# A change to a kernel

A Trainium2 kernel in raw Bass. Each change is traced through the code before it is run; then its result is given, and at the end why.

## The inputs

From the reference program:

~~~python
kernel_name = 'mk_recurrent_d2_jaxref_r8_03f8a8'
~~~

The reference program's inputs, by name, type and shape:

~~~text
L0_attn_x: float32 [8, 512, 128]
L0_attn_Wz: float32 [128, 128]
L0_attn_bz: float32 [128]
L0_attn_Wx: float32 [128, 128]
L0_attn_bx: float32 [128]
L0_attn_WB: float32 [128, 16]
L0_attn_bB: float32 [16]
L0_attn_WC: float32 [128, 16]
L0_attn_bC: float32 [16]
L0_attn_Wdt: float32 [128, 128]
L0_attn_bdt: float32 [128]
L0_attn_A_log: float32 [128, 16]
L0_attn_Wout: float32 [128, 128]
L0_attn_bout: float32 [128]
L0_ffn_router_w: float32 [8, 128]
L0_ffn_w1_w: float32 [8, 512, 128]
L0_ffn_w1_b: float32 [8, 512]
L0_ffn_w2_w: float32 [8, 128, 512]
L0_ffn_w2_b: float32 [8, 128]
L0_ffn_wg_w: float32 [8, 512, 128]
L0_ffn_wg_b: float32 [8, 512]
L1_attn_WQ: float32 [128, 128]
L1_attn_WK: float32 [128, 128]
L1_attn_WV: float32 [128, 128]
L1_ffn_w_ln1: float32 [128]
L1_ffn_Wq: float32 [128, 1024]
L1_ffn_Wkva: float32 [128, 48]
L1_ffn_Wkvb: float32 [16, 512]
L1_ffn_Wo: float32 [1024, 128]
L1_ffn_w_ln2: float32 [128]
L1_ffn_Wgate: float32 [128, 8]
L1_ffn_expert_bias: float32 [8]
L1_ffn_Wg: float32 [8, 128, 64]
L1_ffn_Wu: float32 [8, 128, 64]
L1_ffn_Wd: float32 [8, 64, 128]
L1_ffn_sWg: float32 [1, 128, 64]
L1_ffn_sWu: float32 [1, 128, 64]
L1_ffn_sWd: float32 [1, 64, 128]
~~~

## The kernel

This version passes the check below. Parts that the changes do not touch are left out, as marked.

~~~python
from contextlib import ExitStack
import numpy as np
import concourse.bass as bass
from concourse import mybir
ALU = mybir.AluOpType
ACT = mybir.ActivationFunctionType
AX = mybir.AxisListType.X
F32 = mybir.dt.float32
BF16 = mybir.dt.bfloat16
F32R = mybir.dt.float32r
U32 = mybir.dt.uint32
P = 128
B, L = 8, 512
J = L // P
# ... lines 15 to 21 left out
MT = E * I1 // P
# ... lines 23 to 32 left out
WEIGHTS = [
    ("ident", [P, P]), ("sel_bc", [96, 32]), ("mask", [P, P]), ("mask_t", [P, P]), ("cos", [P, L]), ("sin", [P, L]),
    ("one_row", [P, 1]), ("lower", [P, E * E]), ("sel_den", [P, 4]), ("sel_comb", [3 * E, MT * P]),
# ... lines 36 to 38 left out
    ("before", [P, P]), ("ones", [P, P]), ("steps", [P, T]), ("tiles", [P, NT]),
# ... lines 40 to 42 left out
    ("router1", [P, E]), ("bias1", [P, E]), ("wg1", [P, (MT + 1) * P]), ("wu1", [P, MT * P]), ("wd1", [P, (MT + 1) * P]),
# ... lines 44 to 46 left out
LAYER0_ONLY = {"before", "ones", "steps", "tiles", "router0"}
# ... lines 48 to 50 left out
FIRST = ("ident", "router0")
COUNTS = ("before", "ones", "steps", "tiles")
# ... lines 53 to 70 left out
        bank = [ctx.enter_context(nc.psum_tensor(f"bank{i}", [P, 2, L], F32)) for i in range(4)]
        def bk(i):
            return bank[i // 2][:, i % 2, :]
# ... lines 74 to 121 left out
    def link(ins):
        count[0] += 1
        ins.then_inc(sem, 1)
        eng.wait_ge(sem, count[0])
# ... lines 126 to 142 left out
class Scan:
# ... lines 144 to 175 left out
    def take_dt(self, act, b, at):
        af, v, s, c = self.nc.scalar.activation, self.v, self.s, self.c
# ... lines 178 to 183 left out
        af(v["log_dt"][:], v["log_dt"][:], ACT.Exp, scale=-1.0).then_inc(s["sc_exp"], 1)
# ... lines 185 to 187 left out
    def take_z(self, act, b, at):
# ... lines 189 to 191 left out
        self.nc.scalar.activation(self.v["z"][:], at, ACT.Tanh, bias=self.half_bz[:], scale=0.5).then_inc(self.s["sc_z"], 1)
    def decay(self, act, b, k, landed=None):
# ... lines 194 to 198 left out
        for j in range(PER):
            state = PER * k + j
            last = self.nc.scalar.activation(self.v["a"][:, n % 2, j, 1:L], self.v["dt"][:, 1:L], ACT.Exp,
                                             scale=self.neg_a[:, state:state + 1])
# ... lines 203 to 252 left out
        to = v["ub"] if k >= 1 else v["y"]
# ... lines 254 to 272 left out
def route(nc, sems_of_stage, bk, c, x, xs, t):
# ... lines 274 to 277 left out
    with ExitStack() as own:
# ... lines 279 to 295 left out
        slot = sb("slot", [P, T, E])
# ... lines 297 to 318 left out
        with nc.Block() as block:
            @block.sync
            def _(sp):
# ... lines 322 to 338 left out
                late = 0
                for name, _ in WEIGHTS:
                    if name in ("wg1", "wu1"):
                        sp.dma_start(c[name][:, 0:MT * P], w[name][:, 0:MT * P]).then_inc(t["late_in"], 16)
                        shared = MT * P + (I1 if name == "wg1" else 0)
                        sp.dma_start(c["wg1"][:, shared:shared + I1], w[name][:, MT * P:MT * P + I1]).then_inc(t["late_in"], 16)
                        late += 2
                    elif name in LATE:
                        load(name, t["late_in"])
                        late += 1
# ... lines 349 to 354 left out
                late += 1
# ... lines 356 to 358 left out
                for b in range(SCANNED, B):
                    sp.wait_ge(s["xnt_ready"], b + 1)
                    sp.dma_start(t["xnt_d"][b], xn_t_all[:, b * L:(b + 1) * L]).then_inc(t["late_in"], 16)
                    late += 1
# ... lines 363 to 368 left out
                for table, name, first_half, second_half in tables:
                    for low in (0, 64):
# ... lines 371 to 373 left out
                        late += 3
                for low in (0, 64):
                    for table, name, half in ((t["cos_q"], "cos", even), (t["sin_q"], "sin", odd)):
                        rows = w[name][half, :].unsqueeze(1).to_broadcast([16, 4, L])
                        sp.dma_start(table[low:low + 64, :], rows).then_inc(t["late_in"], 16)
                        late += 1
                sp.wait_ge(s["rows_out"], 16 * B)
                sp.wait_ge(s["rows16_in"], 64)
                sp.wait_ge(t["late_in"], 16 * late)
            @block.tensor
            def _(pe):
                mm = nc.tensor.matmul
                pe.wait_ge(s["first_in"], 16 * len(FIRST))
                for b in range(B + 1):
                    if b < B:
# ... lines 389 to 391 left out
                        for j in range(J):
                            last = nc.tensor.transpose(bk(b % 4)[:, j * P:(j + 1) * P], rows_all[:, b * J + j, :], c["ident"][:])
# ... lines 394 to 407 left out
                nc.tensor.transpose(bk(3)[:, 0:E * XB // P], bias_rows[:, :],
                                    c["ident"][0:E * XB // P, 0:E * XB // P]).then_inc(s["cols_psum"], 1)
                pe.wait_ge(s["others_in"], 16 * len(OTHERS))
                nc.tensor.transpose(bk(2)[:, 0:P], c["wq1"][:], c["ident"][:])
                nc.tensor.transpose(bk(2)[:, P:2 * P], c["wk1"][:], c["ident"][:]).then_inc(s["weights_psum"], 1)
# ... lines 413 to 444 left out
            def _(act):
                af = nc.scalar.activation
                act.wait_ge(s["eps_ready"], 1)
                for b in range(B + 1):
# ... lines 449 to 451 left out
                    if b >= 1:
                        act.wait_ge(s["xnt_psum"], b)
                        af(xn_t_all[:, (b - 1) * L:b * L], bk((b - 1) % 4), ACT.Copy).then_inc(s["xnt_ready"], 1)
# ... lines 455 to 461 left out
                af(counted[:], bk(5)[:, 0:P], ACT.Copy).then_inc(s["counted_ready"], 1)
                af(lane[:], bk(5)[:, P:P + 1], ACT.Copy).then_inc(s["lane_ready"], 1)
                scan.logarithm(act, 0)
                act.wait_ge(s["cols_psum"], 1)
                af(t["bcol"][:], bk(3)[:, 0:E * XB // P], ACT.Copy).then_inc(s["cols_ready"], 1)
                act.wait_ge(s["weights_psum"], 1)
                af(c["wq1"][:], bk(2)[:, 0:P], ACT.Copy, scale=float(P) ** -0.5)
                af(c["wk1"][:], bk(2)[:, P:2 * P], ACT.Copy).then_inc(s["weights_ready"], 1)
                act.wait_ge(s["latent_psum"], 1)
                latent = bk(1)[:, 0:H * LAT].rearrange("p (t pp par f) -> p t par pp f", t=2, pp=4, par=2)
                for tile in range(2):
                    for par in range(2):
                        last = af(wq_kind[:, 2, tile, 64 * par:64 * par + 64].rearrange("p (f pp) -> p pp f", pp=4),
                                  latent[:, tile, par, :, :], ACT.Copy)
                last.then_inc(s["latent_ready"], 1)
                act.wait_ge(s["both_psum"], 1)
                af(wqk1[:], bk(2)[:, 2 * P:3 * P], ACT.Copy).then_inc(s["both_ready"], 1)
# ... lines 479 to 482 left out
                for n in range(4):
                    last = af(wvo[32 * n:32 * n + LAT, :, :], bk(2)[32 * n:32 * n + LAT, :].rearrange("p (g f) -> p g f", g=4), ACT.Copy)
                last.then_inc(s["values_ready"], 1)
                act.wait_ge(s["lane_ready"], 1)
                for part in range(PARTS):
                    lo, hi = part * T // PARTS, (part + 1) * T // PARTS
                    act.wait_ge(s["tile_ready"], part + 1)
                    for i in range(lo, hi):
                        af(named[:, i, :, 0, :], at_tile[:, i, :, :], ACT.Copy, scale=float(i))
                    af(named[:, lo:hi, :, 1, :], at_tile[:, lo:hi, :, :], ACT.Copy, scale=lane[:]).then_inc(s["named_ready"], 1)
            @block.gpsimd
            def _(pool):
# ... lines 495 to 516 left out
                g_.tensor_copy(t["ident16"][:], c["ident"][:])
# ... lines 518 to 631 left out
def experts0(nc, sems_of_stage, bk, c, xs, ys, t):
# ... lines 633 to 635 left out
    with ExitStack() as own:
# ... lines 637 to 661 left out
        with nc.Block() as block:
# ... lines 663 to 687 left out
            def _(pe):
                mm = nc.tensor.matmul
                def turn_rows(w):
# ... lines 691 to 694 left out
                    for i in range(2):
                        last = nc.tensor.transpose(bk(4)[:, i * P:(i + 1) * P], xrow[:, 2 * w + i, :], c["ident"][:])
# ... lines 697 to 759 left out
            def _(act):
                af = nc.scalar.activation
                def take_rows(w):
# ... lines 763 to 765 left out
                    af(xcol[:, w % 3, :], bk(4)[:, 0:ROWS], ACT.Copy).then_inc(s["xcol_ready"], 1)
                def take_outputs(w):
                    act.wait_ge(s["down_psum"], 2 * (w + 1))
                    af(flat(yrow[:, 2 * w:2 * w + 2, :]), bk(5)[:, 0:ROWS], ACT.Copy).then_inc(s["yrow_ready"], 1)
# ... lines 770 to 789 left out
                def late(m):
                    at = chunk_due(m)
                    return m >= 2 and at is not None and at[1] % 2 == 0
# ... lines 793 to 795 left out
                for m in range(NT + 2):
# ... lines 797 to 800 left out
                    if late(m):
# ... lines 802 to 804 left out
                    if not late(m):
# ... lines 806 to 885 left out
WHEN = dict(
    gather=-27, fetch=-23, weigh_first=-23, combine=-22, silu0=-21, end0=-20, roots=-20, norm=-19, turn_xn=-18, scale=-18, turn_xr=-17,
# ... lines 888 to 890 left out
    heads_a=29, heads_b=30, squares=31, roots2=31, scale2=32, turn2=33, router=35, rank=38, gates_a=38, gates_b=39, ups_a=39, ups_b=40,
    turn_gates=41, gate_hidden=44, down_a=46, down_b=47, final=48, result=49)
# ... lines 893 to 907 left out
ROWS_KEPT = 3
DENS, INVERT, SPREAD, TAKE = 7, 8, 8, 11
def layer1(nc, sems_of_stage, bk, bank, c, x, ys, out, t):
# ... lines 911 to 915 left out
    with ExitStack() as own:
# ... lines 917 to 919 left out
        xn = sb("xn", [P, ROWS_KEPT, J, P])
# ... lines 921 to 929 left out
        srow = sb("srow", [P, 2, J, P])
# ... lines 931 to 948 left out
        x2 = sb("x2", [P, J, P])
        hm = sb("hm", [P, MT + 1, L])
# ... lines 951 to 954 left out
        ahead_bc = (x2[:].rearrange("p j d -> p (j d)"), srow[:, 0, :, :].rearrange("p j d -> p (j d)"))
        q1 = work_a
        xm, xm_t, ffn = work_a, work_b, work_a
        def rows_of(tile):
            return tile[:].rearrange("p (j d) -> p j d", j=J)
        names = ("x_in moe0_ready tanh0_ready grow_ready var_ready rstd_ready rrms_ready xn_ready xnt_psum xnt_ready xr_ready xrt_psum xrt_ready "
# ... lines 961 to 963 left out
                 "att_psum x2_ready ssq_ready rrms2_ready xm_ready xmt_psum xmt_ready logits_psum logits_used shifted exp_ready gates_ready "
                 "gates_psum gates_t_ready gates_out gates_in g1_psum silu1_ready u1_psum hm1_ready hm_ready moe_psum moe_ready tanh_ready "
                 "out_ready stored dve_chain pool_chain moe0_parts tanh0_parts grow_parts pick_ready half0_ready shift_ready "
                 "ahead_in ahead_psum ahead_taken ahead_exp ahead_ln ahead_sum ahead_bc_out ahead_x_out ahead_dt_out x_landed dt_landed")
        s = dict(zip(names.split(), sems_of_stage(" ".join("l1_" + n for n in names.split()), own, taken)))
        max_in = sems_of_stage("l1_max_in0 l1_max_in1", own, taken)
        q_in = sems_of_stage("l1_q_in0 l1_q_in1", own, taken)
        rows_gathered = t["rows_gathered"]
        first_rows = sems_of_stage(" ".join(f"l1_first_rows{j}" for j in range(J)), own, taken)
        key_groups = (((0, 0),), ((1, 0), (3, 3 * P)), ((2, 0),))
        KG = len(key_groups)
        query_groups = (((3, 0),), ((2, 0), (0, 3 * P)), ((1, 0),))
        def due(slot, what):
            b, rest = divmod(slot - WHEN[what], SLOTS)
            return b if rest == 0 and 0 <= b < B else None
        def late(slot, what, by=3):
            b = due(slot - by, what)
            return b if b == B - 2 else b if (b := due(slot, what)) != B - 2 else None
        def hidden_at(b, n):
# ... lines 983 to 988 stand in the diff
            m = 2 * b + tile
            if kind < 2:
                eng.wait_ge(s["rope_ready"], 2 * m + kind + 1)
            else:
                eng.wait_ge(s["lat_ready"], m + 1)
            if m >= 3 and kind == 0:
                eng.wait_ge(s["st_psum"], 12 * (m - 2))
            for par in range(2):
                low = 64 * par + 16 * kind
                eng.dma_start(q_all[low:low + 16, m % 3, :, :].bitcast(F32),
                             query_rows_of[tile][64 * par:64 * par + 64, kind, :]).then_inc(q_in[tile], 16)
        def scan_start(b):
            return SCAN_START + SCAN_STRIDE * NC * (b - SCANNED)
        def scan_due(slot, what):
            for b in range(SCANNED, B):
                after, bank_of = SCAN_PIECES[scan_start(b) % SLOTS][what]
                if slot == scan_start(b) + after and not (b >= AHEAD and what in ONLY_FIRST):
                    return b, bank_of
# ... lines 1007 to 1016 left out
        with nc.Block() as block:
            @block.sync
            def _(sp):
                def fetch_x(b):
                    if b >= 3:
                        sp.wait_ge(s["out_ready"], b - 2)
# ... lines 1023 to 1071 left out
                def store(b):
                    sp.wait_ge(s["out_ready"], b + 1)
                    sp.dma_start(out[b].rearrange("(j p) d -> p j d", p=P), rows_of(ffn)).then_inc(s["stored"], 16)
                fetch_x(0)
                for slot in range(SLOT0, SLOT1):
# ... lines 1077 to 1123 left out
                    if (b := late(slot, "result", 8)) is not None:
# ... lines 1125 to 1127 left out
            def _(pe):
                mm = nc.tensor.matmul
                tr = nc.tensor.transpose
                ident = c["ident"]
                held = {}
                def claim(n, taker, count):
                    if n in held:
                        pe.wait_ge(*held[n])
                    held[n] = (taker, count)
                    return bk(n)
# ... lines 1138 to 1141 left out
                def ahead_entries():
                    pe.wait_ge(s["ahead_in"], 16 * (B - AHEAD))
                    pe.wait_ge(scan.s["sc_rows"], SCANNED)
                    to = claim(7, s["ahead_taken"], 1)
# ... lines 1146 to 1221 left out
                def turn_maxima(quad):
                    pe.wait_ge(s["max_used"], 6 * (quad + 1))
                    to = claim(7, s["nmt_ready"], quad + 1)
                    tr(to[0:4 * J, 0:P], neg_max[:, quad % 2, :, :].rearrange("p h i -> p (h i)"), ident[:]).then_inc(s["nmt_psum"], 1)
                def rows_to_t(to, rows, sem):
                    for j in range(J):
                        last = tr(to[:, j * P:(j + 1) * P], rows[:, j, :], ident[:])
                    last.then_inc(s[sem], 1)
                def queries(b, tile):
                    if b == 0:
                        keep_clock(bk(2), 6 if tile == 0 else 8)
                    pe.wait_ge(s["xrt_ready"], b + 1)
                    for kind in range(2):
                        last = mm(claim(5 + kind, s["rope_used"], 2 * b + tile + 1), wq_kind[:, kind, tile, :], xr_t[:],
                                  start=True, stop=True)
                    last.then_inc(s["rope_psum"], 1)
                def latents(b, tile):
                    mm(claim(6 + tile, s["lat_ready"], 2 * b + tile + 1), wq_kind[:, 2, tile, :], xr_t[:],
                       start=True, stop=True).then_inc(s["lat_psum"], 1)
                def gate_part(b, n, to):
                    taken = (s["silu1_ready"], (MT + 1) * b + n + 1) if n < MT else (s["hm1_ready"], hidden_at(b, MT))
                    mm(claim(to, *taken), c["wg1"][:, n * P:(n + 1) * P], xm_t[:],
                       start=True, stop=True).then_inc(s["g1_psum"], 1)
                def up_part(b, n, to):
                    mm(claim(to, s["hm1_ready"], hidden_at(b, n)), c["wu1"][:, n * P:(n + 1) * P], xm_t[:],
                       start=True, stop=True).then_inc(s["u1_psum"], 1)
# ... lines 1248 to 1254 stand in the diff
                              start=(g == 0 and j == 0), stop=(g == 3 and j == J - 1))
                def last_reciprocals():
                    turned_dens = claim(6, s["den_ready"], 1)
                    wide = claim(7, s["yn_ready"], QUADS)
                    rows = o[:, (QUADS - 1) % HEADS_KEPT, :]
                    pe.wait_ge(s["o_ready"], QUADS)
                    for j in range(J):
                        last = mm(turned_dens[:, 4 * j:4 * j + 4], rows[:, j * P:(j + 1) * P], ident[:, LAT:P:32], start=True, stop=True)
                    last.then_inc(s["den_psum"], 1)
                    pe.wait_ge(s["yn_ready"], QUADS - 2)
                    for j in range(J):
                        for g in range(2):
                            heads_part(bk(2), B - 1, g, j)
                    pe.wait_ge(s["den_ready"], 1)
                    for j in range(J):
                        for h in range(4):
                            last = mm(wide[32 * h:32 * h + 32, j * P:(j + 1) * P], prob[:, j, h:h + 1].to_broadcast([P, 32]), ident[:],
                                      start=True, stop=True)
# ... lines 1273 to 1277 left out
                    last.then_inc(s["att_psum"], 1)
                    down_part(B - 2, 2, bk(5))
                    down_part(B - 2, 3, bk(5)).then_inc(s["moe_psum"], 1)
                def last_experts():
# ... lines 1282 to 1286 left out
                    pe.wait_ge(s["x2_ready"], B)
                    up_part(b, 1, 2)
                    pe.wait_ge(s["gates_ready"], B)
                    for j in range(J):
                        last = tr(bk(3)[0:E, j * P:(j + 1) * P], gates[:, j, :], ident[:])
# ... lines 1292 to 1296 left out
                    for n, to in enumerate((4, 1, 0, 2)):
                        mm(claim(to, s["hm_ready"], B + n), pick_two[:, n * P:(n + 1) * P], gates_t, start=True, stop=True).then_inc(s["wide_psum"], 1)
                def last_down():
                    b = B - 1
                    to = claim(5, s["moe_ready"], B)
                    pe.wait_ge(s["hm1_ready"], (MT + 1) * B)
                    for n in (MT, 0, 1, 2, 3):
                        if n < MT:
                            pe.wait_ge(s["hm_ready"], B + n)
                        for j in range(J):
                            last = mm(to[:, j * P:(j + 1) * P], hm[:, n, j * P:(j + 1) * P], c["wd1"][:, n * P:(n + 1) * P],
                                      start=(n == MT and j == 0), stop=(n == MT - 1 and j == J - 1))
                    last.then_inc(s["moe_psum"], 1)
                scan.project_out(pe, SCANNED - 1, bk(2))
                for slot in range(SLOT0, SLOT1):
# ... lines 1312 to 1323 left out
                    if slot == LAST_SLOT + 1:
                        down_part(B - 2, 1, bk(5))
                        last_reciprocals()
                    if (quad := quad_due(slot, 6 - LEAD)) is not None:
                        turn_maxima(quad)
                    if (at := scan_due(slot, "out")) is not None:
                        scan.project_out(pe, at[0], claim(at[1], scan.s["sc_rows"], at[0] + 1))
                    if (at := scan_due(slot, "z")) is not None:
                        if at[0] >= AHEAD:
                            pe.wait_ge(s["xts_in"], 16 * (at[0] - SCANNED + 1))
                        scan.project("z", claim(at[1], scan.s["sc_z"], at[0] + 1), xn_ts[:])
                    if (at := scan_due(slot, "bc")) is not None:
                        pe.wait_ge(s["xts_in"], 16 * (at[0] - SCANNED + 1))
                        scan.project("bc", claim(at[1], scan.s["sc_bc"], at[0] + 1), xn_ts[:])
                    if (at := scan_due(slot, "dt")) is not None:
                        scan.project("dt", claim(at[1], scan.s["sc_dtr"], at[0] + 1), xn_ts[:])
                    if (at := scan_due(slot, "x")) is not None:
                        scan.project("x", claim(at[1], scan.s["sc_u"], at[0] + 1), xn_ts[:])
                    if (b := due(slot, "heads_a")) is not None and b < B - 1:
                        to = claim(5, s["x2_ready"], b + 1)
                        pe.wait_ge(s["yn_ready"], 4 * b + 3)
# ... lines 1345 to 1350 stand in the diff
                            last = heads_part(bk(5), b, 3, j)
                        last.then_inc(s["att_psum"], 1)
                    if slot == WHEN["ahead"]:
                        ahead_entries()
                        ahead_steps(AHEAD, B - 1)
                    if (b := due(slot, "turn_xn")) is not None:
                        to = claim(7, s["xnt_ready"], b + 1)
                        if b == 0:
                            keep_clock(to, 10)
                        pe.wait_ge(s["xn_ready"], b + 1)
                        rows_to_t(to, xn[:, b % ROWS_KEPT, :, :], "xnt_psum")
                        if b == 0:
                            ahead_steps(B - 1, B)
                    if (b := due(slot, "turn_xr")) is not None:
                        pe.wait_ge(s["xr_ready"], b + 1)
                        rows_to_t(claim(6, s["xrt_ready"], b + 1), xr, "xrt_psum")
                    if (b := due(slot, "turn2")) is not None:
                        to = claim(7, s["xmt_ready"], b + 1)
                        if b == B - 1:
# ... lines 1370 to 1372 left out
                    if (b := due(slot, "key")) is not None:
# ... lines 1374 to 1376 left out
                        mm(claim(5, s["k_used"], b + 1), wk_kind[:, 0, :], xr_t[:], start=True, stop=True)
                        mm(claim(6, s["k_used"], b + 1), wk_kind[:, 1, :], xr_t[:], start=True, stop=True).then_inc(s["k_psum"], 1)
                    if (b := due(slot, "router")) is not None:
                        pe.wait_ge(s["xmt_ready"], b + 1)
                        to = claim(7, s["logits_used"], b + 1)
# ... lines 1382 to 1392 left out
                    if (b := due(slot, "values")) is not None:
                        if b == 0:
                            keep_clock(bk(2), 7)
                        to = claim(5, s["vaug_ready"], b + 1)
# ... lines 1397 to 1414 left out
                    if (b := due(slot, "turn_gates")) is not None and b < B - 1:
                        pe.wait_ge(s["gates_ready"], b + 1)
                        to = claim(6, s["gates_t_ready"], b + 1)
                        tr(to[0:J * E, 0:P], gates[:].rearrange("p j e -> p (j e)"), ident[:]).then_inc(s["gates_psum"], 1)
                    if (b := due(slot, "qk1")) is not None:
                        pe.wait_ge(s["xnt_ready"], b + 1)
                        mm(claim(5, s["qk1_ready"], b + 1), t["wqk1"][:], xn_t[:], start=True, stop=True).then_inc(s["qk1_psum"], 1)
                        to = claim(7, s["v1_ready"], b + 1)
# ... lines 1423 to 1425 left out
                    if (b := due(slot, "scores1")) is not None:
                        pe.wait_ge(s["qk1_ready"], b + 1)
                        for g in range(KG):
                            to = claim(5 + g, s["p1_ready"], 3 * b + g + 1)
# ... lines 1430 to 1434 left out
                    if (b := due(slot, "turn1")) is not None:
                        pe.wait_ge(s["p1_ready"], 3 * b + 3)
                        for g in range(KG):
                            to = claim(5 + g, s["pt_ready"], 3 * b + g + 1)
                            for kt, at in key_groups[g]:
                                for i in range(kt, J):
                                    gi, col = {3: (0, 0), 2: (1, 0), 0: (1, 3 * P), 1: (2, 0)}[i]
                                    last = tr(to[:, at + (i - kt) * P:at + (i - kt + 1) * P], p1[:, gi, col + kt * P:col + (kt + 1) * P], ident[:])
                            last.then_inc(s["pt_psum"], 1)
                    if (b := due(slot, "average1")) is not None:
                        pe.wait_ge(s["pt_ready"], 3 * b + 3)
                        pe.wait_ge(s["v1_ready"], b + 1)
                        to = claim(5, s["srow_ready"], b + 1)
                        for i in range(J):
                            for kt in range(i + 1):
                                gk, col = {0: (0, 0), 1: (1, 0), 3: (1, 3 * P), 2: (2, 0)}[kt]
                                last = mm(to[:, i * P:(i + 1) * P], p1_t[:, gk, col + (i - kt) * P:col + (i - kt + 1) * P], v1[:, kt, :],
                                          start=(kt == 0), stop=(kt == i))
                        last.then_inc(s["av1_psum"], 1)
# ... lines 1454 to 1466 stand in the diff
                        pe.wait_ge(s["hm_ready"], B - 1)
                        down_part(B - 2, 0, to)
            @block.scalar
            def _(act):
                af = nc.scalar.activation
                def exponentials(slot):
                    kg = slot % 6 // 2
                    act.wait_ge(s["st_psum"], slot + 1)
                    if slot >= RING:
                        quad, r = divmod(slot - RING, 6)
                        act.wait_ge(s["av_done"], KG * quad + r // 2 + 1)
                    width = sum(L - kt * P for kt, _ in key_groups[kg])
                    af(probs[:, slot % RING, :, 0:width], bank[1][:, :, 0:width], ACT.Exp, scale=0.125).then_inc(s["p_ready"], 1)
                def take_quad(quad):
                    act.wait_ge(s["av_done"], KG * (quad + 1))
                    if quad >= HEADS_KEPT:
                        act.wait_ge(s["att_psum"], (quad - HEADS_KEPT) // 4 + 1)
                    af(o[:, quad % HEADS_KEPT, :], bk(4), ACT.Copy).then_inc(s["o_ready"], 1)
                def take_maxima(quad):
# ... lines 1486 to 1488 left out
                    af(neg_max_t[:, quad % 2, :], bk(7)[0:4 * J, 0:P], ACT.Copy).then_inc(s["nmt_ready"], 1)
                def latents(b, tile):
# ... lines 1491 to 1496 left out
                    af(query_rows_of[tile][:, 2, :], bk(6 + tile), ACT.Copy).then_inc(s["lat_ready"], 1)
                def silus(b, first, last_n, banks):
                    for n, at in zip(range(first, last_n), banks):
                        act.wait_ge(s["g1_psum"], (MT + 1) * b + n + 1)
                        if n == 0 and b == 0:
                            act.wait_ge(s["ahead_dt_out"], 16 * (B - AHEAD))
                        if n == 0 and b >= 1:
                            act.wait_ge(s["moe_psum"], b)
                        if n < MT:
# ... lines 1506 to 1523 left out
                for slot in range(SLOT0, SLOT1):
# ... lines 1525 to 1546 left out
                    if slot == WHEN["combine"]:
                        for j in range(J):
                            act.wait_ge(s["moe0_parts"], j + 1)
                            af(grow0[:, j, :], expert_out[:, 0, j, :], ACT.Tanh, scale=0.5).then_inc(s["tanh0_parts"], 1)
# ... lines 1551 to 1553 left out
                                take_ahead_x(AHEAD, B - 1)
                    if (b := due(slot, "weigh_first")) is not None and b >= 1:
                        act.wait_ge(rows_gathered, 16 * 2 * J * b)
                        for j in range(J):
                            last = af(expert_out[:, 0, j, :], expert_out[:, 0, j, :], ACT.Copy, scale=t["gate2"][:, 0, b * J + j:b * J + j + 1])
                        last.then_inc(s["half0_ready"], 1)
                    if (at := scan_due(slot, "dt")) is not None:
                        scan.take_dt(act, at[0], bk(at[1]))
                    if (at := scan_due(slot, "log")) is not None:
                        scan.logarithm(act, at[0])
                    if (at := chunk_due(slot, -1)) is not None:
                        scan.decay(act, *at, (s["dt_landed"], 16 * (at[0] - SCANNED)) if at[0] >= AHEAD else None)
                    if slot == WHEN["ahead_exp"]:
                        act.wait_ge(s["ahead_taken"], 9)
                        af(ahead_log, ahead_log, ACT.Exp, scale=-1.0).then_inc(s["ahead_exp"], 1)
                    if slot == WHEN["ahead_ln"]:
                        act.wait_ge(s["ahead_exp"], 1)
                        af(ahead_log, ahead_log, ACT.Ln, bias=1.0).then_inc(s["ahead_ln"], 1)
                        nc.scalar.preload_act_table(ACT.Exp)
# ... lines 1573 to 1578 stand in the diff
                        for j in range(J):
                            last = af(work_b[:, j * P:(j + 1) * P], x2_of(b)[:, j, :], ACT.Square, accum_out=ssq[:, j:j + 1])
                        last.then_inc(s["ssq_ready"], 1)
                    if (b := due(slot, "norm")) is not None and b >= 1:
                        act.wait_ge(s["shift_ready"], b)
                        if b >= ROWS_KEPT:
                            act.wait_ge(s["x2_ready"], b - ROWS_KEPT + 1)
                        for j in range(J):
                            last = af(xn[:, b % ROWS_KEPT, j, :], xt[:, b % 3, j, :], ACT.Identity, scale=rstd[:, j:j + 1], bias=shift[:, j:j + 1])
                        last.then_inc(s["xn_ready"], 1)
                    if (b := due(slot, "scale")) is not None and b >= 1:
                        act.wait_ge(s["xn_ready"], b + 1)
                        act.wait_ge(s["rrms_ready"], b + 1)
                        for j in range(J):
                            last = af(xr[:, j, :], xn[:, b % ROWS_KEPT, j, :], ACT.Copy, scale=rrms[:, j:j + 1])
                        last.then_inc(s["xr_ready"], 1)
                    if (b := due(slot, "scale2")) is not None and b < B - 1:
                        act.wait_ge(s["rrms2_ready"], b + 1)
                        if b >= 1:
                            act.wait_ge(s["stored"], 16 * b)
                        for j in range(J):
                            last = af(xm_of(b)[:, j, :], x2_of(b)[:, j, :], ACT.Copy, scale=rrms2[:, j:j + 1])
                        last.then_inc(s["xm_ready"], 1)
                    if (b := due(slot, "turn_xn")) is not None:
                        act.wait_ge(s["xnt_psum"], b + 1)
                        af(xn_t[:], bk(7), ACT.Copy).then_inc(s["xnt_ready"], 1)
# ... lines 1605 to 1607 left out
                    if (b := due(slot, "turn_xr")) is not None:
                        act.wait_ge(s["xrt_psum"], b + 1)
                        af(xr_t[:], bk(6), ACT.Copy, scale=c["ln1"][:]).then_inc(s["xrt_ready"], 1)
                        if b == 0:
                            take_ahead_dt(AHEAD + 1, B)
                    if (b := due(slot, "turn2")) is not None:
                        act.wait_ge(s["xmt_psum"], b + 1)
                        act.wait_ge(s["ssq_ready"], b + 1)
                        af(xm_t[:], bk(7), ACT.Copy, scale=c["ln2"][:]).then_inc(s["xmt_ready"], 1)
                    if (b := due(slot, "key")) is not None:
                        act.wait_ge(s["kk_ready"], b + 1)
                        af(kr[:, b % 2, :], kk[:, b % 2, :], ACT.Copy).then_inc(s["kr_ready"], 1)
# ... lines 1620 to 1625 left out
                    if (b := due(slot, "values")) is not None:
                        act.wait_ge(s["vaug_psum"], b + 1)
                        af(vaug[:, b % 2, :, 0:LAT], bk(5).rearrange("p (j f) -> p j f", j=J)[:, :, 0:LAT], ACT.Copy).then_inc(s["vaug_ready"], 1)
# ... lines 1629 to 1631 left out
                    if due(slot, "gates_a") == B - 1:
                        silus(B - 1, 0, 5, (7, 5, 6, 4, 1))
                        act.wait_ge(s["gates_psum"], B)
                        af(gates_t, bk(3)[0:E, :], ACT.Copy).then_inc(s["gates_t_ready"], 1)
                    elif (b := due(slot, "gates_a")) is not None:
                        silus(b, 0, 3, (7, 5, 6))
                    if (b := due(slot, "gates_b")) is not None and b < B - 1:
                        silus(b, 3, 5, (7, 5))
                    if (b := due(slot, "turn_gates")) is not None and b < B - 1:
                        act.wait_ge(s["gates_psum"], b + 1)
                        if b >= 1:
                            act.wait_ge(s["gates_out"], 16 * b)
                        af(gates_rows, bk(6)[0:J * E, 0:P], ACT.Copy).then_inc(s["gates_t_ready"], 1)
                    if (b := due(slot, "qk1")) is not None:
                        act.wait_ge(s["qk1_psum"], b + 1)
                        af(q1[:], bk(5), ACT.Copy).then_inc(s["qk1_ready"], 1)
                        act.wait_ge(s["v1_psum"], b + 1)
                        af(v1[:].rearrange("p j d -> p (j d)"), bk(7), ACT.Copy).then_inc(s["v1_ready"], 1)
                    if (b := due(slot, "turn1")) is not None:
                        act.wait_ge(q_in[1], 96 * (b + 1))
                        if b >= 2:
                            act.wait_ge(s["hm_ready"], b - 1)
                        for g in range(KG):
                            width = sum(L - kt * P for kt, _ in key_groups[g])
# ... lines 1656 to 1665 stand in the diff
                g_ = nc.gpsimd
                for slot in range(SLOT0, SLOT1):
                    if slot == LAST_SLOT + 1:
                        pool.wait_ge(s["p_ready"], SLOTS * B)
                        g_.tensor_copy(pick_two.rearrange("e (n w) -> e n w", n=E),
                                       c["ident"][32:32 + E, 32:32 + E].unsqueeze(2).to_broadcast([E, E, 64])).then_inc(s["pick_ready"], 1)
                        pool.wait_ge(s["pick_ready"], 1)
                    if slot == SCAN_START - 7:
                        for k in range(2):
                            for what in range(2):
                                scan.load_rows(pool, SCANNED, k, what)
                    for what, ahead in ((0, 7), (1, 5)):
                        if (at := chunk_due(slot, -ahead)) is not None and at > (SCANNED, 1):
                            if at == (SCANNED, 2) and what == 0:
                                pool.wait_ge(q_in[0], 96)
                            scan.load_rows(pool, *at, what, (s["ahead_bc_out"], 16 * (B - AHEAD)) if at[0] >= AHEAD else None)
                    if (b := due(slot, "gather")) is not None:
                        if b == 1:
                            pool.wait_ge(s["grow_parts"], J)
# ... lines 1685 to 1706 left out
            def _(dve):
# ... lines 1708 to 1757 left out
                def add_heads(b, at):
                    dve.wait_ge(s["att_psum"], b + 1)
                    v.tensor_tensor(x2_of(b), xn[:, b % ROWS_KEPT, :, :], bk(at).rearrange("p (j d) -> p j d", j=J), ALU.add).then_inc(s["x2_ready"], 1)
                def hidden(b, n, at):
                    dve.wait_ge(s["silu1_ready"], (MT + 1) * b + n + 1)
                    if n < MT:
                        dve.wait_ge(s["u1_psum"], MT * b + n + 1)
# ... lines 1765 to 1767 left out
                v.memset(hm[I1:P, MT, :], 0.0)
                scan.finish(dve, SCANNED - 1, bk(2))
                for slot in range(SLOT0, SLOT1):
# ... lines 1771 to 1790 left out
                    if slot == LAST_SLOT + 1:
# ... lines 1792 to 1797 left out
                        add_heads(B - 1, 2)
# ... lines 1799 to 1811 left out
                        dve.wait_ge(rows_gathered, 16 * 2 * J * b)
                        dve.wait_ge(s["half0_ready"], b)
                        for j in range(J):
                            last = v.scalar_tensor_tensor(expert_out[:, 0, j, :], expert_out[:, 1, j, :],
                                                          t["gate2"][:, 1, b * J + j:b * J + j + 1],
                                                          expert_out[:, 0, j, :], ALU.mult, ALU.add)
                        last.then_inc(s["moe0_ready"], 1)
                    if (b := due(slot, "end0")) is not None and b >= 1:
                        dve.wait_ge(s["tanh0_ready"], b)
                        v.scalar_tensor_tensor(grow0[:], grow0[:], 1.0, expert_out[:, 0, :, :], ALU.add, ALU.mult).then_inc(s["grow_ready"], 1)
                        dve.wait_ge(s["grow_ready"], b)
                        dve.wait_ge(scan.s["sc_rows"], b + 1)
                        link(v.scalar_tensor_tensor(grow0[:], t["scan"]["rows"][:, b % 3, :, :], 0.5, grow0[:], ALU.mult, ALU.mult))
                        dve.wait_ge(s["x_in"], 16 * (b + 1))
                        link(v.tensor_tensor(xt[:, b % 3, :, :], xt[:, b % 3, :, :], grow0[:], ALU.add))
                        for j in range(J):
                            last = v.bn_stats(stats[:, j, :], xt[:, b % 3, j, :])
                        link(last)
# ... lines 1830 to 1837 stand in the diff
                            v.scalar_tensor_tensor(shift[:], mv[:, :, 0], -1.0, rstd[:], ALU.mult, ALU.mult).then_inc(s["shift_ready"], 1)
                        else:
                            for j in range(J):
                                last = v.tensor_scalar(xn[:, b, j, :], xt[:, b, j, :], mv[:, j, 0:1], rstd[:, j:j + 1],
                                                       ALU.subtract, ALU.mult)
                            last.then_inc(s["xn_ready"], 1)
                    if (b := due(slot, "scale")) == 0:
                        dve.wait_ge(s["xn_ready"], b + 1)
                        dve.wait_ge(s["rrms_ready"], b + 1)
                        v.tensor_tensor(xr[:], xn[:, b % ROWS_KEPT, :, :], rrms[:].unsqueeze(2).to_broadcast([P, J, P]), ALU.mult).then_inc(s["xr_ready"], 1)
                    if (b := due(slot, "scale2")) == B - 1:
                        dve.wait_ge(s["x2_ready"], b + 1)
                        dve.wait_ge(s["rrms2_ready"], b + 1)
                        v.tensor_tensor(xm_of(b), x2_of(b), rrms2[:].unsqueeze(2).to_broadcast([P, J, P]), ALU.mult).then_inc(s["xm_ready"], 1)
                    if (b := due(slot, "key")) is not None:
                        dve.wait_ge(s["k_psum"], b + 1)
                        if b >= 1:
                            dve.wait_ge(s["rope_ready"], 4 * b)
                        v.tensor_tensor(kk[:, b % 2, :], bk(5), cos_k[:], ALU.mult)
# ... lines 1857 to 1878 left out
                    if due(slot, "ups_a") == B - 1:
                        for n, at in ((0, 0), (MT, 1), (1, 2), (2, 7), (3, 5)):
# ... lines 1881 to 1885 left out
                    elif (b := due(slot, "ups_a")) is not None:
                        hidden(b, 0, 6)
                        hidden(b, MT, 5)
# ... lines 1889 to 1897 left out
                        last.then_inc(s["max1_ready"], 1)
                    if (b := due(slot, "gate_hidden")) is not None and b < B - 1:
                        dve.wait_ge(s["gates_in"], 32 * (b + 1))
                        dve.wait_ge(s["hm1_ready"], (MT + 1) * (b + 1))
                        v.tensor_tensor(hm[:, 0:MT, :], hm[:, 0:MT, :], gate_wide[:], ALU.mult).then_inc(s["hm_ready"], 1)
                    if (at := scan_due(slot, "make_dt")) is not None:
                        scan.make_dt(dve, at[0])
                    if slot == WHEN["ahead_add"]:
                        dve.wait_ge(s["ahead_taken"], 9)
                        dve.wait_ge(s["ahead_ln"], 1)
                        v.tensor_tensor(ahead_relu[:, 0:B - AHEAD, :], ahead_relu[:, 0:B - AHEAD, :], ahead_log, ALU.add).then_inc(s["ahead_sum"], 1)
                    if slot == 0:
                        dve.wait_ge(s["ahead_bc_out"], 16 * (B - AHEAD))
                    if (b := landing_due(slot, -2)) is not None:
                        dve.wait_ge(s["x_landed"], 16 * (b - SCANNED))
                        dve.wait_ge(s["dt_landed"], 16 * (b - SCANNED))
                        scan.multiply_landed(dve, b)
                    if (at := scan_due(slot, "x")) is not None:
                        scan.make_u(dve, at[0], bk(at[1]))
# ... lines 1917 to 1928 stand in the diff
                    if (b := due(slot, "average1")) is not None:
                        dve.wait_ge(s["av1_psum"], b + 1)
                        dve.wait_ge(s["rden1_ready"], b + 1)
                        if b >= 2:
                            dve.wait_ge(s["out_ready"], b - 1)
                        v.tensor_tensor(srow[:, b % 2, :, :], bk(5).rearrange("p (j d) -> p j d", j=J),
                                        rden1[:].unsqueeze(2).to_broadcast([P, J, P]), ALU.mult).then_inc(s["srow_ready"], 1)
                    if (quad := quad_due(slot, INVERT)) is not None and quad < QUADS - 1:
                        dve.wait_ge(s["dens_in"], 16 * (quad + 1))
                        if quad >= 1:
                            dve.wait_ge(s["rec_out"], 16 * quad)
                        v.reciprocal(recs[:], dens[:]).then_inc(s["recip_ready"], 1)
                    if (quad := quad_due(slot, TAKE)) is not None and quad < QUADS - 2:
                        take_heads(quad)
        nc.all_engine_barrier(sems_to_clear=span(taken))
def shape_tables():
    rows = np.arange(P)
    lane = rows % 64
    freq = (1.0 / np.float32(100000.0) ** (np.arange(0, ROPE, 2, dtype=np.float32) / np.float32(ROPE))).astype(np.float32)
# ... lines 1948 to 1962 left out
    tile_col = np.arange(MT * P)
    sel_comb = np.arange(3 * E)[:, None] % E == tile_col[None, :] // I1
    tables = {
        "ident": np.eye(P), "sel_bc": sel_bc, "mask": np.where(rows[None, :] > rows[:, None], MASKED, 0.0),
# ... lines 1967 to 1971 left out
def lay_out(i):
# ... lines 1973 to 1991 left out
    down = i["L1_ffn_Wd"].reshape(MT, P, P).transpose(1, 0, 2)
    down_shared = np.concatenate([i["L1_ffn_sWd"][0], np.zeros((P - I1, P), np.float32)])[:, None, :]
    return {
# ... lines 1995 to 2008 left out
        "wd1": np.concatenate([down, down_shared], axis=1).reshape(P, (MT + 1) * P),
# ... lines 2010 to 2030 left out
~~~

## The check

Each version is built for the chip and then run in the instruction-level simulator with its race detector on. The run must end, and the outputs must be finite and agree with the reference within bounds. A version can fail by a data race, a semaphore race, a deadlock, NaN or inf, wrong values, a read of memory that it has not written, or a refusal by the build. The simulator fills memory that was never written with NaN and refuses most reads of bytes that still belong to an earlier tile.

## Change 1, to the kernel above

~~~diff
--- before.py
+++ after.py
@@ -983,6 +983,8 @@
             return (MT + 1) * b + (1, 3, 4, 5, 2)[n]
         def x2_of(b):
             return x2[:] if b < B - 1 else xn[:, b % ROWS_KEPT, :, :]
+        def summed(b):
+            return bk(6).rearrange("p (j d) -> p j d", j=J) if b < B - 2 else x2_of(b)
         def xm_of(b):
             return rows_of(xm) if b < B - 1 else grow0[:]
         def query_rows(eng, b, tile, kind):
@@ -1248,7 +1250,7 @@
                 def down_part(b, j, to):
                     for n in range(MT + 1):
                         last = mm(to[:, j * P:(j + 1) * P], hm[:, n, j * P:(j + 1) * P], c["wd1"][:, n * P:(n + 1) * P],
-                                  start=(n == 0), stop=(n == MT))
+                                  start=(n == 0 and b >= B - 2), stop=(n == MT and (j == J - 1 or b >= B - 2)))
                     return last
                 def heads_part(to, b, g, j):
                     return mm(to[:, j * P:(j + 1) * P], o[:, (4 * b + g) % HEADS_KEPT, j * P:(j + 1) * P], wvo[:, g, :],
@@ -1345,6 +1347,7 @@
                         for j in range(J):
                             for g in range(3):
                                 heads_part(to, b, g, j)
+                        mm(to, ident[:], xn[:, b % ROWS_KEPT, :, :].rearrange("p j d -> p (j d)"), start=False, stop=False)
                     if (b := due(slot, "heads_b")) is not None and b < B - 1:
                         pe.wait_ge(s["yn_ready"], 4 * (b + 1))
                         for j in range(J):
@@ -1454,13 +1457,14 @@
                     if due(slot, "down_a") == B - 1:
                         last_down()
                     elif (b := due(slot, "down_a")) is not None and b != B - 2:
-                        to = claim(5, s["moe_ready"], b + 1)
+                        to = claim(6, s["out_ready"], b + 1)
+                        mm(to, ident[:], x2[:].rearrange("p j d -> p (j d)"), start=True, stop=False)
                         pe.wait_ge(s["hm_ready"], b + 1)
                         for j in range(J // 2):
                             down_part(b, j, to)
                     if (b := due(slot, "down_b")) is not None and b < B - 2:
                         for j in range(J // 2, J):
-                            last = down_part(b, j, bk(5))
+                            last = down_part(b, j, bk(6))
                         last.then_inc(s["moe_psum"], 1)
                     if slot == LAST_SLOT:
                         to = claim(5, s["moe_ready"], B - 1)
@@ -1573,6 +1577,11 @@
                     if (b := due(slot, "silu0")) is not None and b >= 1:
                         act.wait_ge(s["moe0_ready"], b)
                         af(grow0[:], expert_out[:, 0, :, :], ACT.Tanh, scale=0.5).then_inc(s["tanh0_ready"], 1)
+                    if (b := due(slot, "heads_b")) is not None and b < B - 1:
+                        act.wait_ge(s["att_psum"], b + 1)
+                        if b >= 1:
+                            act.wait_ge(s["out_ready"], b)
+                        af(x2[:].rearrange("p j d -> p (j d)"), bk(5), ACT.Copy).then_inc(s["x2_ready"], 1)
                     if slot == LAST_SLOT + 2 or ((b := due(slot, "squares")) is not None and b < B - 1):
                         b = B - 1 if slot == LAST_SLOT + 2 else b
                         act.wait_ge(s["x2_ready"], b + 1)
@@ -1656,10 +1665,13 @@
                             act.wait_ge(s["pt_psum"], 3 * b + g + 1)
                             af(p1_t[:, g, 0:width], bk(5 + g)[:, 0:width], ACT.Copy).then_inc(s["pt_ready"], 1)
                     if (b := late(slot, "final")) is not None:
-                        act.wait_ge(s["moe_ready"], b + 1)
+                        if b < B - 2:
+                            act.wait_ge(s["moe_psum"], b + 1)
+                        else:
+                            act.wait_ge(s["moe_ready"], b + 1)
                         if b == B - 1:
                             act.wait_ge(s["stored"], 16 * b)
-                        af(rows_of(ffn), x2_of(b), ACT.Tanh, scale=0.5).then_inc(s["tanh_ready"], 1)
+                        af(rows_of(ffn), summed(b), ACT.Tanh, scale=0.5).then_inc(s["tanh_ready"], 1)
             @block.gpsimd
             def _(pool):
                 link = chain_of(pool, s["pool_chain"])
@@ -1830,8 +1842,6 @@
                         for j in range(J):
                             last = v.bn_aggr(mv[:, j, :], stats[:, j, :])
                         last.then_inc(s["var_ready"], 1)
-                    if (b := due(slot, "heads_b")) is not None and b < B - 1:
-                        add_heads(b, 5)
                     if (b := due(slot, "norm")) is not None:
                         dve.wait_ge(s["rstd_ready"], b + 1)
                         if b >= 1:
@@ -1917,12 +1927,18 @@
                     if (b := due(slot, "turn1")) is not None:
                         dve.wait_ge(s["p1_ready"], 3 * b + 3)
                         v.reciprocal(rden1[:], den1[:]).then_inc(s["rden1_ready"], 1)
-                    if (b := late(slot, "down_b")) is not None:
+                    if (b := late(slot, "down_b")) is not None and b >= B - 2:
                         dve.wait_ge(s["moe_psum"], b + 1)
                         v.tensor_tensor(x2_of(b), x2_of(b), bk(5).rearrange("p (j d) -> p j d", j=J), ALU.add).then_inc(s["moe_ready"], 1)
                     if (b := late(slot, "result", 8)) is not None:
+                        if b < B - 2:
+                            dve.wait_ge(s["moe_psum"], b + 1)
+                            v.scalar_tensor_tensor(srow[:, b % 2, :, :], srow[:, b % 2, :, :], 0.5, summed(b),
+                                                   ALU.mult, ALU.mult).then_inc(s["moe_ready"], 1)
+                        else:
+                            dve.wait_ge(s["moe_ready"], b + 1)
+                            link(v.scalar_tensor_tensor(srow[:, b % 2, :, :], srow[:, b % 2, :, :], 0.5, summed(b), ALU.mult, ALU.mult))
                         dve.wait_ge(s["moe_ready"], b + 1)
-                        link(v.scalar_tensor_tensor(srow[:, b % 2, :, :], srow[:, b % 2, :, :], 0.5, x2_of(b), ALU.mult, ALU.mult))
                         dve.wait_ge(s["tanh_ready"], b + 1)
                         link(v.scalar_tensor_tensor(rows_of(ffn), rows_of(ffn), 1.0, srow[:, b % 2, :, :], ALU.add, ALU.mult))
                         v.tensor_tensor(rows_of(ffn), rows_of(ffn), xt[:, b % 3, :, :], ALU.add).then_inc(s["out_ready"], 1)
~~~

### Trace

1. Hunks in order.
- `summed(b)`: a view of bank 6 for b < B-2, else `x2_of(b)`.
- `down_part`: start and stop flags are narrowed for b < B-2.
- `heads_a`: an identity matmul adds xn into bank 5.
- `down_a`/`down_b`: the bank moves from 5 to 6, the taker becomes `out_ready`, and an identity matmul of x2 opens the bank.
- ACT at `heads_b`: copies bank 5 to x2 and increments `x2_ready`.
- ACT `final`: waits on `moe_psum` and reads `summed`.
- DVE: `add_heads(b, 5)` is removed, the `down_b` add remains only for b >= B-2, and `result` reads bank 6 and increments `moe_ready`.

2. Bank 5 flags. With B = 8, `heads_part` has `start=(g == 0 and j == 0)`. That first matmul clears the bits of the whole bank. The other j blocks find clear bits and overwrite. After j = 0..3 and g = 0..2, all 512 columns are set. The new matmul has `start=False`, writes 512 fp32 columns (one bank) and adds xn. `heads_b` then adds g = 3 with stop at j = 3. The Trainium skill's PSUM page gives exactly this rule, so the sum is xn plus attention, as `add_heads` gave.

3. Does xn hold block b at that read? PE waited `pe.wait_ge(s["xn_ready"], b + 1)` at `turn_xn`, slot 24b-18 if SLOTS is 24 (four quads of six), well before 24b+29. The overwrite by `norm` at b+3 waits `x2_ready >= b + 1`, which follows `att_psum`, which follows the matmul in PE order. The slot is safe. Operands: xn and ident already meet in `rows_to_t`, and the [P, 512] moving shape is legal.

4. Bank 6 flags. `mm(to, ident[:], x2..., start=True, stop=False)` writes all 512 columns. Each `down_part` with b < B-2 then has start False everywhere, so all five n terms add. Stop comes only at n == MT, j == J-1, in `down_b`. For b = 6, start at n == 0 remains, in bank 5 as before. For b = 7, `last_down` has its own flags. The values are right.

5. x2 as an ACT output, b = 0. `ahead_bc` aliases x2, and a DMA reads it. DVE waited `ahead_bc_out` at slot 0 before its old write; the writer is now ACT. Is ACT ordered after that DMA? ACT waits `att_psum >= 1`; PE issued that after `yn_ready >= 4`. The printed DVE loop calls `take_heads(quad)` at TAKE = 11 or later, behind the slot 0 wait. The body of `take_heads` is left out, but its name and place make it the producer of `yn_ready`. The chain then covers the DMA.

6. x2 for b = 1 to 6. Earlier readers are ACT `squares` and `scale2`, and the PE identity matmul. ACT waits `out_ready >= b`. Block b-1's result is at slot 24(b-1)+49 = 24b+25, before 24b+30. That result waited `moe_psum >= b`, later in PE order than the x2 matmul. At b = 6 the wait is for 6, met by block 5, which is not late. No cycle appears here.

7. The removed `add_heads` took with it a DVE wait on `att_psum`. `roots2` is left out, but ACT signals `ssq_ready` after `x2_ready`. The claim on bank 5 has taker `x2_ready`, now incremented after the ACT copy, so the release is still correct. PE reads x2 at slot 46 after `xmt_ready`, which lies behind ACT's x2 write.

8. Two engines now increment `x2_ready`: ACT for b = 0..6, DVE for b = 7. Can the eighth come before the seventh? `add_heads(B - 1, 2)` waits `att_psum >= 8`. PE gives that after claiming bank 5 for later work, which waited on `x2_ready` for block 6. The increments are ordered. `moe_ready` is incremented only by DVE: six from `result`, two from the late adds. Its waits count 1 to 8 in order.

9. Bank 6 held from slot 46 to 49. Another claim on bank 6 at slot 47 or 48 would make PE wait for `out_ready`, while ACT might need PE scores to reach `final`. The printed fixed users are `turn_xr` (-17, residue 7), `ups_a`'s `hidden(b, 0, 6)` at 15 and `turn_gates` at 17. None falls in 22..1. The slots of `scores1`, `turn1`, `key`, the queries and the scan pieces are left out; no cycle is shown.

10. ACT `final` (48) and DVE `result` (49) both wait only on `moe_psum` before reading bank 6. DVE waits `tanh_ready` only after its own read. So a read and a read of one bank are unordered. The Trainium skill's PSUM page says that on silicon ScalarE and VectorE reads of one bank and quadrant at the same time raise a collision. Neither writes bytes, so no value depends on their order, and they stand one slot apart. PE's overwrite waits `out_ready`, which follows both. The rule is not closed by a semaphore; whether the check reports two reads is not shown.

11. ffn is work_a. ACT `final` no longer waits for DVE. Its earlier uses as xm and q1 are written by ACT and read by PE, whose `moe_psum` is later. The DVE add after `result` waits `tanh_ready`. The store wait before q1's rewrite is ACT's `stored` wait in `scale2`, not altered.

12. `result`: `scalar_tensor_tensor` has srow in SBUF and one PSUM input, which is legal. `dve.wait_ge(s["moe_ready"], b + 1)` follows it in both branches, before srow is read again. For b = 6, `summed` is x2 in SBUF, with final at +3 and result at +8, after the late add.

13. Weighing. Values, flags, counts and write orders close. The riskiest new access is the pair of bank 6 reads in step 10; against a later write it is closed by `claim(6, s["out_ready"], b + 1)`. A report of the read pair as a bank conflict is the main danger, and a hidden claim on bank 6 the second. The forecast is a pass, with limited confidence.

Verdict before the run: it passes the check (chance of passing: 60 in 100).

### Result

The version failed with a data race.

~~~text
PsumBankConflict: PSUM bank conflict (core 0): DVE READ(bank3) and the earlier Activation READ(bank3) both use PSUM bank 6, partitions 0-31, and nothing orders them: the earlier instruction is Activation instruction #586 and engine DVE is only synchronized with Activation instructions through #584.
Prior Instruction I-11971 : ACT Activation wait:S[l1_moe_psum]>=1 out=[dt.float32@work_a_set:[[512, 128], [1, 512]]] in=[dt.float32@bank3_set:[[1024, 128], [1, 512]], 0, 0.5, 0] func=ActivationFunctionType.Tanh  update:S[l1_tanh_ready]++1
Current Instruction I-14284 : DVE TensorScalarPtr wait:S[l1_moe_psum]>=1 out=[dt.float32@srow_set:[[1024, 128], [1, 512]]] in=[dt.float32@srow_set:[[1024, 128], [1, 512]], 0.5, dt.float32@bank3_set:[[1024, 128], [1, 512]]] op0=AluOpType.mult reverse0=False op1=AluOpType.mult reverse1=False apply_transpose=False is_tensor_scalar_addr=False is_scalar_tensor_tensor=True is_tensor_tensor_scan=False negate_second_output=False  update:S[l1_moe_ready]++1
Prior Instruction Traceback:
  File
~~~

## Trying a fix

Step 10 found this fault: the message's bank 6 readers are the ACT `Tanh` of `final` and the DVE `result` multiply, both waiting only `l1_moe_psum` >= 1. DVE must wait `tanh_ready` before its read; the existing wait comes too late. The traceback is cut.

~~~diff
--- before.py
+++ after.py
@@ -1934,4 +1934,5 @@
                         if b < B - 2:
                             dve.wait_ge(s["moe_psum"], b + 1)
+                            dve.wait_ge(s["tanh_ready"], b + 1)
                             v.scalar_tensor_tensor(srow[:, b % 2, :, :], srow[:, b % 2, :, :], 0.5, summed(b),
                                                    ALU.mult, ALU.mult).then_inc(s["moe_ready"], 1)
~~~

`tanh_ready` is incremented by the ACT read itself, so DVE's read of bank 6 starts after it. ACT's `final` waits only `moe_psum` for these blocks, so no cycle arises, and DVE already waited for the same count one instruction later. No count changes. What remains is a hidden claim on bank 6 between slots 46 and 49, or a later access in left-out lines that the first stop hid. A pass is likely. Chance of passing: 82 in 100.

The patched version passed the check.

The run confirms that the added wait clears the report and shows no second fault under the check; the patched version was not run on a chip. It cures the fault: for b < B - 2, DVE's read of bank 6 now follows ACT's. The bank rule itself would accept either order of the two reads; the patch puts ACT first. Given up is only the possible overlap of those two reads. No other printed place needs the same mend. Change 1's other hunks passed together, not each alone.

## Why change 1 failed

The rule that decides the case is that two engines in one PSUM bank and quadrant must be ordered, read against read included. The message applies it, and the Trainium skill's PSUM page states it. One PE increment that releases both readers gives them no order.

In the passing kernel both lines read `x2_of(b)`, which is SBUF, so this bank rule did not touch them.

That page measured `PSUM_COLLISION` and mostly wrong data for overlapping ScalarE and VectorE reads, so results on a chip can be wrong when these overlap. This kernel on a chip: not run.

The trace in hindsight. Step 10 found the exact pair and the missing order, then set it aside: "Neither writes bytes, so no value depends on their order, and they stand one slot apart." Neither half makes the pair safe. The first conclusion is false where the reads overlap, since the PSUM page says colliding reads return wrong data. The second is true of the printed slots but orders nothing, since a slot is only a position in each engine's own instruction stream. The page's words "reads against reads included", with the two waits on `moe_psum` and the late `tanh_ready` wait, showed the broken rule before the run. The check's wording does not name bank conflicts; the result reports this one as a data race.

Step 13 then called this "the main danger" and still forecast a pass. It was right that `claim(6, s["out_ready"], b + 1)` closes the bank against a later PE write, but that line does not order the two reads.

Step 9's list of bank 6 users omits `silus(b, 0, 3, (7, 5, 6))` at `gates_a`, 38. With 24 slots its residue is 14, outside 22 to 1, so the conclusion there stands. The list also omits the bank 6 claims in `latents` (tile 0) and `last_reciprocals`, whose slot numbers the printed lines do not give. The possible hidden claim on bank 6 did not stop the patched version. Step 11's "ACT `final` no longer waits for DVE" is true only for b < B - 2; for the last two blocks the diff keeps the wait on `moe_ready`.

To carry over. When a change puts accesses by two of TensorE, ScalarE and VectorE into one PSUM bank and quadrant, check that every pair of accesses by different engines, reads included, is ordered, for example by a semaphore wait or a chain of such waits; a common producer wait or a later slot does not order them.
